# A change to a kernel

A Trainium2 kernel in raw Bass. Each change is traced through the code before it is run; then its result is given, and at the end why.

## The inputs

From the reference program:

~~~python
kernel_name = 'mk_perceiver_d1_seqx_r4_0f7a23'
~~~

The reference program's inputs, by name, type and shape:

~~~text
x: float32 [8, 64, 256]
ctx_1024: float32 [8, 1601, 256]
mask_BxSxS2_bf0: bool [8, 64, 1601]
L0_xattn_Wq: float32 [256, 256]
L0_xattn_bq: float32 [256]
L0_xattn_Wk: float32 [256, 256]
L0_xattn_bk: float32 [256]
L0_xattn_Wv: float32 [256, 256]
L0_xattn_bv: float32 [256]
L0_xattn_Wo: float32 [256, 256]
L0_xattn_bo: float32 [256]
L0_attn_Wq: float32 [16, 16, 256]
L0_attn_bq: float32 [16, 16]
L0_attn_Wk: float32 [16, 16, 256]
L0_attn_bk: float32 [16, 16]
L0_attn_Wv: float32 [16, 16, 256]
L0_attn_bv: float32 [16, 16]
L0_attn_Wo: float32 [256, 256]
L0_attn_bo: float32 [256]
L0_ffn_W_r: float32 [256, 256]
L0_ffn_W_k: float32 [256, 256]
L0_ffn_W_v: float32 [256, 256]
L0_ffn_mu_r: float32 [256]
L0_ffn_mu_k: float32 [256]
~~~

## The kernel

This version passes the check below. Parts that the changes do not touch are left out, as marked.

~~~python
import concourse.bass as bass
from concourse import mybir
from contextlib import ExitStack
F32 = mybir.dt.float32
F32R = mybir.dt.float32r
BF16 = mybir.dt.bfloat16
I32 = mybir.dt.int32
U8 = mybir.dt.uint8
ALU = mybir.AluOpType
ACT = mybir.ActivationFunctionType
AX = mybir.AxisListType
P = 128
C_ID, C_PAIR, C_HEAD, C_SIDE = 0, 128, 160, 168
CONSTS = 176
class Ring:
    def __init__(self, banks, filled, freed):
        self.banks, self.filled, self.freed = banks, filled, freed
        self.n = len(banks)
    def bank(self, u):
        return self.banks[u % self.n]
    def wait_free(self, eng, u):
        if u >= self.n:
            eng.wait_ge(self.freed[u % self.n], u // self.n)
    def wait_filled(self, eng, u):
        eng.wait_ge(self.filled[u % self.n], u // self.n + 1)
    def wait_taken(self, eng, us):
        last = {}
        for u in us:
            last[u % self.n] = max(u, last.get(u % self.n, 0))
        for n, u in last.items():
            eng.wait_ge(self.freed[n], u // self.n + 1)
# ... lines 32 to 34 left out
):
    B, LQ, D = x.shape
    LK = ctx.shape[1]
    H = 16
    DK = D // H
    DH = D // P
    G = H // 2
    PAIR = 2 * DK
    KT = -(-LK // P)
    KTAIL = LK - (KT - 1) * P
    KPAD = KT * P
    CH = 402
    NCH = 4
    KS = NCH * CH
    T = B * LQ
    TJ = T // P
    LAST = B - 1
    QSCALE = -1.0 / DK ** 0.5
    MASKED = 2.0 ** 60
    PADDED = 2.0 ** 100
    EPS = 1e-5
    RSQRT_SEED = 0x5F3759DF
    assert T % P == 0 and KS >= LK and CH % 2 == 0 and 2 * LQ == P
    PT_TILES = [range(0, 2), range(2, 6), range(6, 10), range(10, 13)]
    LAST_PT = len(PT_TILES) - 1
    NV = NC = (KT + 1) // 2
    CONTEXT_PARTS = [range(0, 3), range(3, NC)]
    NK = DH * NCH
    NW = 7
    def turns_of(*turns):
        return [[(item[0], int(item[1:] or 0)) for item in turn.split()] for turn in turns]
    HEAD = turns_of(
        "L C0 C1 C2 H0 C3 X0 X1 C4 C5 C6 Q0 Q1 K0 G K1 K2 K3 H1 F K4 K5 K6 K7 V0 S V1 M V2 E V3 V4 V5 V6",
    )[0]
    WORK_FIRST = turns_of(
# ... lines 70 to 78 left out
    WORK = turns_of(
# ... lines 80 to 88 left out
    WORK_LAST = turns_of(
# ... lines 90 to 96 left out
        "o0 P0 R P1 P2 P3 k2 b1 T A c1 y3 v1 d1 h3 p0 b2 x3",
    )
    TAIL = turns_of(
        "a2 o1 q3 k3 c2 d2 v2 p1 z0 a3 o2 z1 p2 b3 w5 z2 i2 c3 v3 d3 o3 r0 p3 r1 z3 f0 i3 r2 f1 r3 g0 f2 f3 "
        "g1 g2 g3"
    )[0]
    def plan():
        halves = {"A": 0, "R": 0, "T": 0}
        for b in range(B):
            for g in range(G):
                for kind, n in (WORK_FIRST if b == 0 else WORK if b < LAST else WORK_LAST)[g]:
                    if kind in halves:
                        n = halves[kind]
                        halves[kind] += 1
                    yield b, g, kind, n
    PLAN = list(plan())
    EARLY = TJ - 1
    HEADS = "ab"
    NO_BANK = "SMENRWhik"
    MOVE = {item: n for n, item in enumerate((b, g) for b, g, kind, n in PLAN if kind == "W")}
    BLK, NB = 32, P // 32
    MOVED = 16 * NB * NB
    def use_key(b, g, kind, n):
        if kind == "P":
            return kind, b, g, n
        if kind.islower():
            return kind, n
        if kind in "AT":
            return kind, n
        return ("K", b, n) if kind == "J" else (kind, b + 1 if kind in "CK" else b, n)
    PIECES = [range(0, 4), range(4, 8), range(8, 12), range(12, KT)]
    XQ = {item: n for n, item in enumerate([("X", 0), ("X", 1), ("Q", 0), ("Q", 1)])}
    ORDER = [(kind, 0, n) for kind, n in HEAD if kind in "CKV"] + [use_key(*item) for item in PLAN if item[2] not in NO_BANK]
    USE = {item: u for u, item in enumerate(ORDER)}
    HI_COUNT = {item: n + 1 for n, item in enumerate(i for i in ORDER if i[0] in "CK")}
    STEPS = [item[2:] for item in PLAN if item[2].islower()] + TAIL
    TUSE = {item: n for n, item in enumerate(i for i in TAIL if i[0] not in NO_BANK)}
    with ExitStack() as stack:
        def sb(name, shape, dt):
            return stack.enter_context(nc.sbuf_tensor(name, shape, dt))
        def sem(name):
            return stack.enter_context(nc.semaphore(name))
# ... lines 139 to 169 left out
        mv = sb("mv", [P, TJ, 2], F32)
        rstd = sb("rstd", [P, TJ], F32)
        newton = sb("newton", [P, 5, TJ], F32)
        newton_bits = sb("newton_bits", [P, 1, TJ], I32)
        sbv_col = sb("sbv_col", [P, 3, DH], F32)
        sbo_row = sb("sbo_row", [P, D], F32)
        mus = sb("mus", [P, 2, 2, DH], F32)
        ident = cst[:, C_ID:C_ID + P]
        pair_mask = cst[:, C_PAIR:C_PAIR + PAIR]
        head_mask = cst[:, C_HEAD:C_HEAD + H // DH]
# ... lines 180 to 186 left out
        def part(flat, at, *shape):
            size = 1
            for s in shape:
                size *= s
            v = flat[:, at:at + size]
            if len(shape) == 2:
                return v.rearrange("p (a b) -> p a b", b=shape[1])
            if len(shape) == 3:
                return v.rearrange("p (a b c) -> p a b c", b=shape[1], c=shape[2])
            return v.rearrange("p (a b c d) -> p a b c d", b=shape[1], c=shape[2], d=shape[3])
# ... lines 197 to 203 left out
        Q_TILE, Q_LO_TILE = 2560 // (KT * P), 4608 // (KT * P)
        score_banks = stack.enter_context(nc.psum_tensor("score_banks", [P, 4, 512], F32))
        scores_flat = score_banks[:, :, :].rearrange("p n c -> p (n c)")
        SCORE_CHUNKS = [(at, min(512, KS - at)) for at in range(0, KS, 512)]
        assert len(SCORE_CHUNKS) == 4
        RING = 4
        ring_banks = [stack.enter_context(nc.psum_tensor(f"ring{n}", [P, 512], F32)) for n in range(RING)]
        q_dram = nc.dram_tensor("q_pairs", (2, B, DH, P, P), F32, kind="Internal").ap()
# ... lines 212 to 216 left out
        small_loaded = sem("small_loaded")
# ... lines 218 to 230 left out
        pads_ready = sem("pads_ready")
# ... lines 232 to 247 left out
        blocks_moved = sem("blocks_moved")
        recip_step = sem("recip_step")
        pair_recip_ready = sem("pair_recip_ready")
        attended_ready = sem("attended_ready")
# ... lines 252 to 256 left out
        AT_DIAG = 3 * EARLY * D
        W_SIZE = DH * D
        IN_CONTEXT = {0: 0, 1: W_SIZE, 2: 2 * W_SIZE, 3: 3 * W_SIZE, 5: 4 * W_SIZE + EARLY * D}
        IN_KEYS = {4: 2 * KS, 6: 2 * KS + W_SIZE}
        def w_nat(n):
            return part(flat_c, IN_CONTEXT[n], DH, D) if n in IN_CONTEXT else part(flat_k, IN_KEYS[n], DH, D)
        def wT(n):
            return part(flat_s, n * W_SIZE, DH, D) if n < 3 else part(flat_c, (n - 3) * W_SIZE, DH, D)
        W_Q, W_K, W_V, W_O, W_FR, W_FK, W_FV = range(NW)
        HH = H // DH
        VW = DK + 1
        DIAG, HALF = 2 * DH * HH * LQ, DH * HH * LQ
        V2 = 2 * G * 2 * VW
        def rows_of(j, n, *shape):
            return part(flat_k, n * EARLY * D + j * D, *shape) if j < EARLY else part(flat_p, HALF + n * D, *shape)
        def xn2(j):
            return part(flat_c, 4 * DH * D + j * D, 1, D)[:, 0] if j < EARLY else part(flat_p, HALF + 3 * D, 1, D)[:, 0]
        def xnT2(j):
            return rows_of(j, 0, DH, P)
        def q2T(j):
            return rows_of(j, 1, DH, P)
        def k2T(j):
            return rows_of(j, 2, DH, P)
        def v2(j):
            return part(flat_s, 3 * DH * D, 2, G, 2 * VW) if j < EARLY else part(flat_p, HALF + 4 * D, 2, G, 2 * VW)
        def k2_diag(j):
            return part(flat_k, AT_DIAG, 2 * DH, HH, LQ) if j < EARLY else part(flat_pT, 0, 2 * DH, HH, LQ)
        def p2(j):
            return part(flat_k, AT_DIAG + DIAG, DH, HH, LQ) if j < EARLY else part(flat_p, 0, DH, HH, LQ)
        def p2T(j):
            return part(flat_k, AT_DIAG + DIAG + HALF, DH, 4, P) if j < EARLY else part(flat_pT, DIAG, DH, 4, P)
        o2, gate, kaT, xrT, xkT = xn2, xn2, xnT2, q2T, k2T
# ... lines 289 to 291 left out
        bias_added = sem("bias_added")
        p2_ready = [sem("p2_ready0"), sem("p2_ready1")]
        xn3_ready = sem("xn3_ready")
        scaled_ready = sem("scaled_ready")
        relu_ready = sem("relu_ready")
        ka_ready = sem("ka_ready")
        sum_ready = sem("sum_ready")
        def place(stage, j):
            return (ring, USE[stage, j]) if (stage, j) in USE else (tring, TUSE[stage, j])
        def wait_done(eng, stage, j):
            at, u = place(stage, j)
            at.wait_filled(eng, u)
        def wait_read(eng, *steps):
            for stage, j in steps:
                at, u = place(stage, j)
                at.wait_taken(eng, [u])
        def wait_before(eng, stage, j):
            if 0 < j < EARLY:
                wait_done(eng, stage, j - 1)
        def norm_tiles(stage, j):
            last = [n for kind, n in STEPS if kind == stage and n < j]
            return range(last[-1] + 1 if last else 0, j + 1)
        def wait_weights(eng, *ns):
            for n in ns:
                wait_done(eng, "w", n)
        max2 = sb("max2", [P, TJ, DH, HH], F32)
        recip2 = sb("recip2", [P, TJ, H], F32)
        def moved_T(slot):
            return probsT[:, slot].rearrange("p t c -> p (t c)").rearrange("p (r f) -> p r f", r=NB)
        def stack_keys(eng, half, done, pairs=range(4)):
            for p in pairs:
                g = 4 * half + p
                for n, which in enumerate((0, 0, 1)):
                    eng.dma_start(k_stack[n * PAIR:(n + 1) * PAIR, g, :].bitcast(F32),
                                  keysT[p * PAIR:(p + 1) * PAIR, which, half, :]).then_inc(done[g], 16)
        def load_late_w(eng, n):
            w = (sWq, sWk, sWv, sWo, fWr, fWk, fWv)[n]
            w = w.rearrange("h d e -> (h d) e") if len(w.shape) == 3 else w
            eng.dma_start(w_nat(n), w.rearrange("(t p) n -> p t n", p=P)).then_inc(tail_w_loaded[n], 16)
# ... lines 331 to 345 left out
        def wait_stacked(eng, g, b):
            if b == 0:
                eng.wait_ge(first_stacked[g], 96 if g == 1 else 48)
            else:
                eng.wait_ge(stacked[g], 48 * b)
        SMALL = 16 * 8
        PADS = 3
        block = stack.enter_context(nc.Block())
        @block.sync
        def _(sp):
            def load_mask(b):
                for h2 in range(2):
                    sp.dma_start(mask_b[h2 * LQ:(h2 + 1) * LQ, :], mask[b]).then_inc(mask_loaded, 16)
            def load_q(b, second, pairs=range(4), loaded=None):
                for n, which in enumerate((0, 1, 0)):
                    g = second * 4 + pairs[0]
                    sp.dma_start(q_stack[n * PAIR:(n + 1) * PAIR, g:g + len(pairs), :].bitcast(F32),
                                 q_dram[which, b, second].rearrange("(p r) c -> r p c", p=4)[:, pairs[0]:pairs[-1] + 1])\
                      .then_inc(loaded or (q_second_loaded if second else q_first_loaded), 16)
            def load_piece(n):
                tiles = PIECES[n]
                full = min(tiles[-1] + 1, KT - 1)
                if full > tiles[0]:
                    sp.dma_start(context[:, tiles[0]:full, :],
                                 ctx[0, tiles[0] * P:full * P, :].rearrange("(t p) d -> p t d", p=P)).then_inc(piece_loaded[n], 16)
                if full <= tiles[-1]:
                    sp.dma_start(context[0:KTAIL, KT - 1, :], ctx[0, (KT - 1) * P:LK, :]).then_inc(piece_loaded[n], 16)
            def load_w(n, w):
                sp.dma_start(w_raw[:, n], w.rearrange("(t p) n -> p t n", p=P)).then_inc(w_loaded[n], 16)
# ... lines 375 to 425 left out
        def _(pool):
            for n, v in enumerate((bq, bk, bv)):
                pool.dma_start(cols[:, n, :], v.rearrange("(t p) -> p t", p=P),
                               allow_slow_non_contiguous=True).then_inc(bias_loaded, 16)
            pool.memset(ctxT_hi[:, :, LK:KPAD].bitcast(F32), 0.0).then_inc(pads_ready, 1)
            pool.memset(ctxT_lo[:, :, LK:KPAD].bitcast(F32), 0.0).then_inc(pads_ready, 1)
            pool.memset(mask_add[:, LK:KS], PADDED).then_inc(pads_ready, 1)
            pool.wait_ge(cst_loaded, 16)
            pool.wait_ge(bias_loaded, 48)
# ... lines 435 to 439 left out
            pool.wait_ge(w_hi_ready, 2)
            nc.gpsimd.tensor_tensor(wv_lo[:, :, :], w_raw[:, 2], wv_hi[:, :, :], ALU.subtract).then_inc(wv_ready, 1)
            pool.wait_ge(mask_loaded, 32)
            pool.wait_ge(pads_ready, PADS)
            nc.gpsimd.tensor_scalar(mask_add[:, 0:LK], mask_b[:, :], MASKED, None, ALU.mult).then_inc(mask_ready, 1)
            for half in range(DH):
                pool.wait_ge(q_hi_ready, 2)
                flat = [v[:, half, 1:B].rearrange("p b a q -> p (b a q)") for v in (q_pair, q_pair_hi, q_pair_lo)]
                nc.gpsimd.tensor_tensor(flat[2].bitcast(F32R), flat[0], flat[1], ALU.subtract).then_inc(q_rest_ready, 1)
            def store_q(which, src, stored):
                for half in range(DH):
                    pool.dma_start(q_dram[which, 1:B, half].rearrange("b r c -> r b c"),
                                   src[:, half, 1:B].rearrange("p b a q -> p b (a q)")).then_inc(stored, 16)
# ... lines 453 to 466 left out
            for n, v in enumerate((mu_r, mu_k)):
                pool.dma_start(mus[:, n, 0, :], v.rearrange("(t p) -> p t", p=P),
                               allow_slow_non_contiguous=True).then_inc(small_loaded, 16)
            pool.wait_ge(small_loaded, SMALL)
            pool.wait_ge(xn_ready, TJ)
            for j in range(TJ):
                nc.gpsimd.tensor_tensor(xres[:, j, :], xres[:, j, :], bo_row[:, :], ALU.add).then_inc(bo_added, 1)
            for (b, g), n in MOVE.items():
                pool.wait_ge(blocks_ready, n + 1)
                ring.wait_filled(pool, USE["A", (b * G + g) // 4 - 1])
                for r in range(NB):
                    for s in range(NB):
                        pool.dma_start(moved_T(g % 4)[s * BLK:(s + 1) * BLK, r],
                                       blocks[r * BLK:(r + 1) * BLK, s * KPAD // NB:(s + 1) * KPAD // NB])\
                            .then_inc(blocks_moved, 16)
            def add_bias(j):
                pool.wait_ge(xn2_ready, j + 1)
                nc.gpsimd.tensor_tensor(xres[:, j, :], xres[:, j, :], sbo_row[:, :], ALU.add).then_inc(bias_added, 1)
            for j in range(EARLY):
                add_bias(j)
            for j in range(TJ):
                wait_read(pool, ("q", j))
                if j == 0:
                    wait_weights(pool, 4, 6)
                wait_before(pool, "b", j)
                if j == EARLY:
                    pool.wait_ge(attended_ready, 2 * B)
                for b2 in range(2):
                    nc.gpsimd.tensor_tensor(
                        k2_diag(j)[:, 2 + b2],
                        k2T(j)[:, 1, b2 * LQ:(b2 + 1) * LQ].unsqueeze(1).broadcast_to([P, HH, LQ]),
                        head_mask.unsqueeze(2).broadcast_to([P, HH, LQ]), ALU.mult).then_inc(diag_ready[1], 1)
                if j == EARLY - 1:
                    add_bias(TJ - 1)
        @block.scalar
        def _(act):
            def copy(dst, src):
                return nc.scalar.activation(dst, src, ACT.Copy)
            def context_hi(n, u):
                tiles = min(2, KT - 2 * n)
                width = P * tiles if n < NC - 1 else KTAIL
                ring.wait_filled(act, u)
                src = ring.bank(u)[:, :].rearrange("p (t k) -> p t k", t=DH)[:, :, 0:width]
                copy(ctxT_hi[:, :, 2 * n * P:2 * n * P + width], src).then_inc(hi_ready, 1)
            def keys_hi(n, u, b):
                half, c = divmod(n, NCH)
                ring.wait_filled(act, u)
                if c == 0 and b > 0:
                    for g in range(4 * half, 4 * half + 4):
                        wait_stacked(act, g, b - 1)
                nc.scalar.activation(keysT[:, 0, half, c * CH:(c + 1) * CH].bitcast(F32R), ring.bank(u)[:, 0:CH],
                                     ACT.Identity, bias=cols[:, 1, half:half + 1]).then_inc(hi_ready, 1)
            def exps(s):
                act.wait_ge(masked_ready, s + 1)
                g = s % G
                nc.scalar.activation(probs[:, g % 2, 0:KS], probs[:, g % 2, 0:KS], ACT.Exp,
                                     bias=xmin[:, g % 2:g % 2 + 1], scale=-1.0,
                                     accum_out=psums[:, g:g + 1]).then_inc(probs_ready, 1)
            def tail_part(stage, j):
                if stage in "yhkozig" or (stage == "q" and j < EARLY):
                    return
                at, u = place(stage, j)
                at.wait_filled(act, u)
                bank, freed = at.bank(u), at.freed[u % at.n]
                if stage == "w":
                    if j < 3:
                        act.wait_ge(blocks_moved, MOVED * len(MOVE))
                    else:
                        wait_weights(act, j - 3)
                    copy(wT(j)[:, :, :], bank[:, :].rearrange("p (t d) -> p t d", t=DH)).then_inc(freed, 1)
                elif stage == "x":
                    if j == 0:
                        for g in range(G):
                            wait_stacked(act, g, LAST)
                    copy(xnT2(j).rearrange("p t c -> p (t c)"), bank[:, 0:D]).then_inc(freed, 1)
                elif stage == "q":
                    for n, dst in enumerate((q2T, k2T)):
                        for half in range(DH):
                            c0 = (n * DH + half) * P
                            last = nc.scalar.activation(dst(j)[:, half], bank[:, c0:c0 + P], ACT.Identity,
                                                        bias=sbv_col[:, n, half:half + 1])
                    last.then_inc(freed, 1)
                elif stage == "v":
                    if j == 0:
                        act.wait_ge(blocks_moved, MOVED * len(MOVE))
                    wait_before(act, "o", j)
                    for h2 in range(2):
                        last = nc.scalar.activation(
                            v2(j)[:, :, :, h2 * VW:h2 * VW + DK].rearrange("p b g d -> p (b g) d"),
                            bank[:, :].rearrange("p (a h d) -> p a h d", h=2, d=DK)[:, :, h2, :],
                            ACT.Identity, scale=pair_mask[:, h2 * DK:h2 * DK + 1])
                    last.then_inc(freed, 1)
                elif stage in HEADS:
                    half = HEADS.index(stage)
                    at.wait_taken(act, [u])
                    rows = p2(j)[:, half]
                    nc.scalar.activation(rows, rows, ACT.Exp, scale=DK ** -0.5).then_inc(p2_ready[half], 1)
                elif stage in "cd":
                    wait_before(act, "o", j)
                    copy(p2T(j)[:, "cd".index(stage)], bank[:, :].rearrange("p (g c) -> p g c", c=P)).then_inc(freed, 1)
                elif stage == "p":
                    for half in range(DH):
                        last = nc.scalar.activation(attnT[:, half, j * P:(j + 1) * P], bank[:, half * P:(half + 1) * P],
                                                    ACT.Identity, bias=sbv_col[:, 2, half:half + 1])
                    last.then_inc(freed, 1)
                elif stage == "r":
                    for n, dst in ((0, xrT), (1, xkT)):
                        for half in range(DH):
                            last = nc.scalar.activation(dst(j)[:, half], bank[:, half * P:(half + 1) * P],
                                                        ACT.Copy, scale=mus[:, n, 0, half:half + 1])
                    last.then_inc(scaled_ready, 1)
                else:
                    keys = kaT(j).rearrange("p t c -> p (t c)")
                    nc.scalar.activation(keys, bank[:, 0:D], ACT.Relu).then_inc(relu_ready, 1)
                    nc.scalar.activation(gate(j), bank[:, D:2 * D], ACT.Tanh, scale=0.5).then_inc(freed, 1)
                    act.wait_ge(relu_ready, j + 1)
                    nc.scalar.activation(keys, keys, ACT.Square).then_inc(ka_ready, 1)
            for kind, n in HEAD:
                if kind == "C":
                    context_hi(n, USE["C", 0, n])
                elif kind == "K":
                    keys_hi(n, USE["K", 0, n], 0)
                elif kind == "X":
                    xq.wait_filled(act, XQ["X", n])
                    copy(xnT[:, n, :], xq.bank(XQ["X", n])).then_inc(xq.freed[XQ["X", n]], 1)
                elif kind == "H":
                    act.wait_ge(w_loaded[n + 1], 16)
                    copy((wk_hi, wv_hi)[n][:, :, :], w_raw[:, n + 1]).then_inc(w_hi_ready, 1)
                elif kind == "Q":
                    if n == 0:
                        act.wait_ge(q_scale_ready, 1)
                    xq.wait_filled(act, XQ["Q", n])
                    for h2 in range(2):
# ... lines 600 to 643 left out
        def _(dve):
            steps = [0]
            def link(ins):
                steps[0] += 1
                ins.then_inc(dve_step, 1)
                dve.wait_ge(dve_step, steps[0])
            def layernorm(tiles, dst, ready):
# ... lines 651 to 654 left out
                for j in tiles:
                    last = nc.vector.bn_aggr(mv[:, j, :], stats[:, j, :])
                link(last)
                v = [newton[:, i, 0:n] for i in range(3)]
                y, t, bits = newton[:, 3, 0:n], newton[:, 4, 0:n], newton_bits[:, 0, 0:n]
                link(nc.vector.tensor_scalar(v[0], mv[:, j0:j0 + n, 1], EPS, None, ALU.add))
                nc.vector.tensor_scalar(v[1], v[0], 0.25, None, ALU.mult)
                nc.vector.tensor_scalar(v[2], v[0], 0.0625, None, ALU.mult)
                link(nc.vector.tensor_scalar(bits, v[0].bitcast(I32), 1, None, ALU.logical_shift_right))
                link(nc.vector.tensor_scalar(y.bitcast(I32), bits, -1, RSQRT_SEED, ALU.mult, ALU.add))
                for i in range(3):
                    if n == 1:
                        link(nc.vector.scalar_tensor_tensor(out=t, in0=y, scalar=v[i], in1=y, op0=ALU.mult, op1=ALU.mult))
                    else:
                        link(nc.vector.tensor_tensor(t, y, y, ALU.mult))
                        link(nc.vector.tensor_tensor(t, t, v[i], ALU.mult))
                    link(nc.vector.scalar_tensor_tensor(out=y, in0=t, scalar=-3.0, in1=y, op0=ALU.add, op1=ALU.mult))
                link(nc.vector.tensor_scalar(rstd[:, j0:j0 + n], y, -0.125, None, ALU.mult))
                for j in tiles:
                    nc.vector.tensor_scalar(dst(j), xres[:, j, :], mv[:, j, 0:1], rstd[:, j:j + 1],
                                            ALU.subtract, ALU.mult).then_inc(ready, 1)
            def tail_part(stage, j):
                if stage in "wxvcdpf":
                    return
                if stage in "hi":
                    tiles = norm_tiles(stage, j)
# ... lines 681 to 685 left out
                if stage == "k":
                    if j in (0, EARLY):
                        if j == 0:
                            wait_weights(dve, 4, 6)
                            dve.wait_ge(blocks_moved, MOVED * len(MOVE))
                        ones = v2(j).rearrange("p b g (h d) -> p (b g) h d", h=2)[:, :, :, DK]
                        nc.vector.tensor_copy(ones, pair_mask.rearrange("p (h d) -> p h d", h=2)[:, :, 0].unsqueeze(1)
                                              .broadcast_to([P, 2 * G, 2])).then_inc(ones_ready, 1)
                    wait_read(dve, ("q", j))
                    wait_before(dve, "a", j)
                    for b2 in range(2):
                        nc.vector.tensor_tensor(
                            k2_diag(j)[:, b2],
                            k2T(j)[:, 0, b2 * LQ:(b2 + 1) * LQ].unsqueeze(1).broadcast_to([P, HH, LQ]),
                            head_mask.unsqueeze(2).broadcast_to([P, HH, LQ]), ALU.mult).then_inc(diag_ready[0], 1)
                    return
                at, u = place(stage, j)
# ... lines 703 to 717 left out
                elif stage in HEADS:
# ... lines 719 to 722 left out
                    nc.vector.tensor_tensor(p2(j)[:, half], s,
                                            max2[:, j, half, :].unsqueeze(2).broadcast_to([P, HH, LQ]),
                                            ALU.subtract).then_inc(freed, 1)
                elif stage == "o":
                    o = bank[:, 0:G * 2 * VW].rearrange("p (h d) -> p h d", d=VW)
                    link(nc.vector.reciprocal(recip2[:, j, :], o[:, :, DK]))
                    nc.vector.tensor_tensor(o2(j).rearrange("p (h d) -> p h d", d=DK), o[:, :, 0:DK],
                                            recip2[:, j, :].unsqueeze(2).broadcast_to([P, H, DK]), ALU.mult).then_inc(freed, 1)
                elif stage == "r":
                    dve.wait_ge(scaled_ready, j + 1)
                    for n, dst in ((0, xrT), (1, xkT)):
                        for half in range(DH):
                            mixed = dst(j)[:, half].rearrange("p (b q) -> p b q", q=LQ)[:, :, 1:LQ]
                            before = bank[:, half * P:(half + 1) * P].rearrange("p (b q) -> p b q", q=LQ)[:, :, 0:LQ - 1]
                            last = nc.vector.scalar_tensor_tensor(
                                out=mixed, in0=before, scalar=mus[:, n, 1, half:half + 1], in1=mixed,
                                op0=ALU.mult, op1=ALU.add)
                    last.then_inc(freed, 1)
                else:
                    wait_read(dve, ("f", j))
                    nc.vector.scalar_tensor_tensor(out=gate(j), in0=gate(j), scalar=1.0, in1=bank[:, 0:D],
                                                   op0=ALU.add, op1=ALU.mult).then_inc(freed, 1)
                    at.wait_taken(dve, [u])
                    nc.vector.scalar_tensor_tensor(out=xres[:, j, :], in0=gate(j), scalar=0.5, in1=xres[:, j, :],
                                                   op0=ALU.mult, op1=ALU.add).then_inc(sum_ready, 1)
            def make_mask(b):
                dve.wait_ge(mask_loaded, (b + 1) * 32)
                dve.wait_ge(masked_ready, b * G)
                nc.vector.tensor_scalar(mask_add[:, 0:LK], mask_b[:, :], MASKED, None, ALU.mult).then_inc(mask_ready, 1)
                dve.wait_ge(mask_ready, b + 1)
            def context_lo(n, u, b):
                tiles = min(2, KT - 2 * n)
                width = P * tiles if n < NC - 1 else KTAIL
                dve.wait_ge(hi_ready, HI_COUNT["C", b, n])
                src = ring.bank(u)[:, :].rearrange("p (t k) -> p t k", t=DH)[:, :, 0:width]
                nc.vector.tensor_tensor(ctxT_lo[:, :, 2 * n * P:2 * n * P + width], src,
                                        ctxT_hi[:, :, 2 * n * P:2 * n * P + width], ALU.subtract)\
                    .then_inc(ring.freed[u % ring.n], 1)
            def keys_lo(n, u, b):
                half, c = divmod(n, NCH)
                dve.wait_ge(hi_ready, HI_COUNT["K", b, n])
                nc.vector.scalar_tensor_tensor(
                    out=keysT[:, 1, half, c * CH:(c + 1) * CH].bitcast(F32R), in0=ring.bank(u)[:, 0:CH],
                    scalar=cols[:, 1, half:half + 1], in1=keysT[:, 0, half, c * CH:(c + 1) * CH],
                    op0=ALU.add, op1=ALU.subtract).then_inc(ring.freed[u % ring.n], 1)
            def mask_scores(s):
                dve.wait_ge(scores_ready, s + 1)
                g = s % G
                if divmod(s - 2, G) in MOVE:
                    dve.wait_ge(blocks_ready, MOVE[divmod(s - 2, G)] + 1)
                nc.vector.tensor_tensor_reduce(
                    out=probs[:, g % 2, 0:KS], in0=scores_flat[:, 0:KS], in1=mask_add[:, :],
                    scale=1.0, scalar=3.0e38, op0=ALU.add, op1=ALU.min,
                    accum_out=xmin[:, g % 2:g % 2 + 1]).then_inc(masked_ready, 1)
            def take_values(n, u):
                tiles = min(2, KT - 2 * n)
                ring.wait_filled(dve, u)
                nc.vector.tensor_copy(values[:, 2 * n:2 * n + tiles, :],
                                      ring.bank(u)[:, 0:tiles * D].rearrange("p (t d) -> p t d", d=D))\
                    .then_inc(ring.freed[u % ring.n], 1)
            def q_lo(step, half, lo, hi):
                dve.wait_ge(q_hi_ready, step)
                flat = [v[:, half, lo:hi].rearrange("p b a q -> p (b a q)") for v in (q_pair, q_pair_hi, q_pair_lo)]
                return nc.vector.tensor_tensor(flat[2].bitcast(F32R), flat[0], flat[1], ALU.subtract)
# ... lines 787 to 817 left out
            for b, g, kind, n in PLAN:
                if kind == "M":
                    mask_scores(b * G + g + 1)
                elif kind == "W":
# ... lines 822 to 825 left out
                    else:
                        dve.wait_ge(blocks_moved, MOVED * MOVE[b, g])
                    nc.vector.transpose(blocks.rearrange("p (s t j) -> p t s j", s=NB, j=BLK),
                                        probs[:, g % 2, :].rearrange("p (t s i) -> p t s i", s=NB, i=BLK))\
                        .then_inc(blocks_ready, 1)
                elif kind == "N":
                    make_mask(b + 1)
                    if b == 0:
                        dve.wait_ge(small_loaded, SMALL)
                        nc.vector.tensor_scalar(mus[:, :, 1, :], mus[:, :, 0, :], -1.0, 1.0, ALU.mult, ALU.add)
                elif kind == "R":
                    dve.wait_ge(probs_ready, 4 * n + 4)
                    at = n % DH * 4
                    nc.vector.reciprocal(precip[:, :], psums[:, at:at + 4]).then_inc(recip_step, 1)
                    dve.wait_ge(recip_step, n + 1)
                    nc.vector.tensor_tensor(
                        pair_recip[:, :, :], precip[:, :].unsqueeze(2).broadcast_to([P, 4, PAIR]),
                        pair_mask.unsqueeze(1).broadcast_to([P, 4, PAIR]), ALU.mult).then_inc(pair_recip_ready, 1)
                elif kind == "A":
                    of, half = divmod(n, DH)
# ... lines 846 to 867 left out
        def _(pe):
            def transposes(dst, srcs):
                for n, src in enumerate(srcs):
                    rows, width = src.shape[0], src.shape[1]
                    last = nc.tensor.transpose(dst[0:width, n * P:n * P + rows], src, ident[0:rows, 0:rows])
                return last
            def accumulate(dst, terms):
                for n, (a, c) in enumerate(terms):
                    last = nc.tensor.matmul(dst, a, c, start=(n == 0), stop=(n == len(terms) - 1))
                return last
            def three_passes(dst, terms):
                terms = [t for ah, al, bh, bl in terms for t in ((ah, bh), (al, bh), (ah, bl))]
                for n, (a, c) in enumerate(terms):
                    last = nc.tensor.matmul(dst, a, c, start=(n == 0), stop=(n == len(terms) - 1))
                return last
# ... lines 883 to 899 left out
            def project_keys(n, u):
                half, c = divmod(n, NCH)
                ring.wait_free(pe, u)
                cs = slice(half * P, (half + 1) * P)
                ks = slice(c * CH, (c + 1) * CH)
                three_passes(ring.bank(u)[:, 0:CH],
                             [(wk_hi[:, t, cs], wk_lo[:, t, cs], ctxT_hi[:, t, ks], ctxT_lo[:, t, ks])
                              for t in range(DH)]).then_inc(ring.filled[u % ring.n], 1)
            def project_values(n, u):
                ring.wait_free(pe, u)
                for i, t in enumerate(range(2 * n, min(2 * n + 2, KT))):
                    ks = slice(t * P, (t + 1) * P)
                    last = three_passes(ring.bank(u)[:, i * D:(i + 1) * D],
                                        [(ctxT_hi[:, d, ks], ctxT_lo[:, d, ks], wv_hi[:, d, :], wv_lo[:, d, :])
                                         for d in range(DH)])
                last.then_inc(ring.filled[u % ring.n], 1)
            def project_output(j, bank, w):
                return accumulate(bank[:, 0:D], [(attnT[:, t, j * P:(j + 1) * P], w[:, t, :]) for t in range(DH)])
            def transpose_tokens(j, bank):
                return transposes(bank, [xn2(j)[:, half * P:(half + 1) * P] for half in range(DH)])
            def project_qk(j, bank):
                for n, w in enumerate((W_Q, W_K)):
                    for half in range(DH):
                        at = (n * DH + half) * P
                        last = accumulate(bank[:, at:at + P], [(wT(w)[:, t, half * P:(half + 1) * P], xnT2(j)[:, t])
                                                               for t in range(DH)])
                return last
            def scores(s):
                b, g = divmod(s, G)
                if s:
                    pe.wait_ge(masked_ready, s)
                if g % 4 == 0:
                    pe.wait_ge(q_second_loaded if g else q_first_loaded, (b + 1) * 48)
                wait_stacked(pe, g, b)
                for at, width in SCORE_CHUNKS:
                    last = nc.tensor.matmul(scores_flat[:, at:at + width], q_stack[:, g, :],
                                            k_stack[:, g, at:at + width], start=True, stop=True)
                last.then_inc(scores_ready, 1)
            def tail_part(stage, j):
# ... lines 939 to 953 left out
                elif stage == "y":
                    pe.wait_ge(attended_ready, 4 * (j + 1))
                    if j == 0:
                        pe.wait_ge(small_loaded, SMALL)
                    last = project_output(j, bank, wo)
                elif stage == "x":
# ... lines 960 to 963 left out
                    last = project_qk(j, bank)
                elif stage == "v":
                    wait_read(pe, ("w", W_V))
                    for b2 in range(2):
                        for t in range(DH):
                            for h2 in range(2):
                                last = nc.tensor.matmul(bank[h2 * LQ:(h2 + 1) * LQ, b2 * D:(b2 + 1) * D],
                                                        xnT2(j)[:, t, b2 * LQ:(b2 + 1) * LQ], wT(W_V)[:, t, :],
                                                        start=(t == 0), stop=(t == DH - 1), skip_group_check=True)
                elif stage in HEADS:
                    half = HEADS.index(stage)
                    wait_read(pe, ("q", j))
# ... lines 976 to 1000 left out
                    pe.wait_ge(xn3_ready, j + 1)
                    last = transpose_tokens(j, bank)
                elif stage == "f":
                    wait_read(pe, ("r", j), ("w", W_FK), ("w", W_FR))
                    for half in range(DH):
                        accumulate(bank[:, half * P:(half + 1) * P],
                                   [(wT(W_FK)[:, t, half * P:(half + 1) * P], xkT(j)[:, t]) for t in range(DH)])
                    last = accumulate(bank[:, D:2 * D], [(xrT(j)[:, t], wT(W_FR)[:, t, :]) for t in range(DH)])
                else:
                    pe.wait_ge(ka_ready, j + 1)
                    wait_read(pe, ("w", W_FV))
                    last = accumulate(bank[:, 0:D], [(kaT(j)[:, t], wT(W_FV)[:, t, :]) for t in range(DH)])
# ... lines 1013 to 1097 left out
_INS = ["x", "ctx_1024", "mask_BxSxS2_bf0",
# ... lines 1099 to 1103 left out
def shape_constants(np):
    c = np.zeros((P, CONSTS), np.float32)
    row = np.arange(P)
    c[:, C_ID:C_ID + P] = np.eye(P, dtype=np.float32)
    c[:, C_PAIR:C_PAIR + 32] = (row[:, None] // 64) == (np.arange(32)[None, :] // 16)
    c[:, C_HEAD:C_HEAD + 8] = (row[:, None] // 16) == np.arange(8)[None, :]
    c[:, C_SIDE:C_SIDE + 2] = (row[:, None] // 16) % 2 == np.arange(2)[None, :]
    return c
def kernel(**inputs):
# ... lines 1113 to 1118 left out
    for name in _INS:
        a = _np.ascontiguousarray(inputs[name])
        arrays[f"in_{name}_dram"] = a
        args.append(nc.dram_tensor(f"in_{name}_dram", a.shape, _mybir.dt.from_np(a.dtype), kind="ExternalInput").ap())
    a = shape_constants(_np)
    arrays["in_consts_dram"] = a
    args.append(nc.dram_tensor("in_consts_dram", a.shape, _mybir.dt.from_np(a.dtype), kind="ExternalInput").ap())
    args.append(nc.dram_tensor("out_0_dram", (8, 64, 256), _mybir.dt.float32, kind="ExternalOutput").ap())
# ... lines 1127 to 1130 left out
~~~

## The check

Each version is built for the chip and then run in the instruction-level simulator with its race detector on. The run must end, and the outputs must be finite and agree with the reference within bounds. A version can fail by a data race, a semaphore race, a deadlock, NaN or inf, wrong values, a read of memory that it has not written, or a refusal by the build. The simulator fills memory that was never written with NaN and refuses most reads of bytes that still belong to an earlier tile.

## Change 1, to the kernel above

~~~diff
--- before.py
+++ after.py
@@ -53,7 +53,7 @@
     MASKED = 2.0 ** 60
     PADDED = 2.0 ** 100
     EPS = 1e-5
-    RSQRT_SEED = 0x5F3759DF
+    RSQRT_SEED = 0x5F3759DF - (1 << 22) - (1 << 31)
     assert T % P == 0 and KS >= LK and CH % 2 == 0 and 2 * LQ == P
     PT_TILES = [range(0, 2), range(2, 6), range(6, 10), range(10, 13)]
     LAST_PT = len(PT_TILES) - 1
@@ -97,7 +97,7 @@
         "o0 P0 R P1 P2 P3 k2 b1 T A c1 y3 v1 d1 h3 p0 b2 x3",
     )
     TAIL = turns_of(
-        "a2 o1 q3 k3 c2 d2 v2 p1 z0 a3 o2 z1 p2 b3 w5 z2 i2 c3 v3 d3 o3 r0 p3 r1 z3 f0 i3 r2 f1 r3 g0 f2 f3 "
+        "a2 o1 q3 k3 c2 d2 v2 p1 z0 a3 o2 z1 p2 b3 w5 z2 i2 c3 v3 d3 o3 r0 p3 r1 z3 f0 e0 i3 r2 f1 e1 r3 g0 f2 e2 f3 e3 "
         "g1 g2 g3"
     )[0]
     def plan():
@@ -293,8 +293,9 @@
         p2_ready = [sem("p2_ready0"), sem("p2_ready1")]
         xn3_ready = sem("xn3_ready")
         scaled_ready = sem("scaled_ready")
-        relu_ready = sem("relu_ready")
+        mixed_ready = sem("mixed_ready")
         ka_ready = sem("ka_ready")
+        v2_cleared = sem("v2_cleared")
         sum_ready = sem("sum_ready")
         def place(stage, j):
             return (ring, USE[stage, j]) if (stage, j) in USE else (tring, TUSE[stage, j])
@@ -482,15 +483,20 @@
             def add_bias(j):
                 pool.wait_ge(xn2_ready, j + 1)
                 nc.gpsimd.tensor_tensor(xres[:, j, :], xres[:, j, :], sbo_row[:, :], ALU.add).then_inc(bias_added, 1)
+            def clear_values(j):
+                nc.gpsimd.memset(v2(j), 0.0).then_inc(v2_cleared, 1)
+            pool.wait_ge(blocks_moved, MOVED * len(MOVE))
+            clear_values(0)
             for j in range(EARLY):
                 add_bias(j)
             for j in range(TJ):
+                if j == EARLY:
+                    pool.wait_ge(attended_ready, 2 * B)
+                    clear_values(j)
                 wait_read(pool, ("q", j))
                 if j == 0:
                     wait_weights(pool, 4, 6)
                 wait_before(pool, "b", j)
-                if j == EARLY:
-                    pool.wait_ge(attended_ready, 2 * B)
                 for b2 in range(2):
                     nc.gpsimd.tensor_tensor(
                         k2_diag(j)[:, 2 + b2],
@@ -547,14 +553,12 @@
                                                         bias=sbv_col[:, n, half:half + 1])
                     last.then_inc(freed, 1)
                 elif stage == "v":
-                    if j == 0:
-                        act.wait_ge(blocks_moved, MOVED * len(MOVE))
+                    act.wait_ge(v2_cleared, 1 + j // EARLY)
                     wait_before(act, "o", j)
-                    for h2 in range(2):
-                        last = nc.scalar.activation(
-                            v2(j)[:, :, :, h2 * VW:h2 * VW + DK].rearrange("p b g d -> p (b g) d"),
-                            bank[:, :].rearrange("p (a h d) -> p a h d", h=2, d=DK)[:, :, h2, :],
-                            ACT.Identity, scale=pair_mask[:, h2 * DK:h2 * DK + 1])
+                    for b2 in range(2):
+                        for h2 in range(2):
+                            last = copy(v2(j)[h2 * LQ:(h2 + 1) * LQ, b2, :, h2 * VW:h2 * VW + DK],
+                                        bank[b2 * LQ:(b2 + 1) * LQ, 0:D].rearrange("p (g h d) -> p g h d", h=2, d=DK)[:, :, h2, :])
                     last.then_inc(freed, 1)
                 elif stage in HEADS:
                     half = HEADS.index(stage)
@@ -570,17 +574,17 @@
                                                     ACT.Identity, bias=sbv_col[:, 2, half:half + 1])
                     last.then_inc(freed, 1)
                 elif stage == "r":
-                    for n, dst in ((0, xrT), (1, xkT)):
+                    for n, dst in ((1, xkT), (0, xrT)):
                         for half in range(DH):
-                            last = nc.scalar.activation(dst(j)[:, half], bank[:, half * P:(half + 1) * P],
-                                                        ACT.Copy, scale=mus[:, n, 0, half:half + 1])
-                    last.then_inc(scaled_ready, 1)
+                            nc.scalar.activation(dst(j)[:, half], bank[:, half * P:(half + 1) * P],
+                                                 ACT.Copy, scale=mus[:, n, 0, half:half + 1]).then_inc(scaled_ready, 1)
+                elif stage == "f":
+                    keys = kaT(j).rearrange("p t c -> p (t c)")
+                    nc.scalar.activation(keys, bank[:, 0:D], ACT.Relu).then_inc(freed, 1)
+                    at.wait_taken(act, [u])
+                    nc.scalar.activation(keys, keys, ACT.Square).then_inc(ka_ready, 1)
                 else:
-                    keys = kaT(j).rearrange("p t c -> p (t c)")
-                    nc.scalar.activation(keys, bank[:, 0:D], ACT.Relu).then_inc(relu_ready, 1)
-                    nc.scalar.activation(gate(j), bank[:, D:2 * D], ACT.Tanh, scale=0.5).then_inc(freed, 1)
-                    act.wait_ge(relu_ready, j + 1)
-                    nc.scalar.activation(keys, keys, ACT.Square).then_inc(ka_ready, 1)
+                    nc.scalar.activation(gate(j), bank[:, 0:D], ACT.Tanh, scale=0.5).then_inc(freed, 1)
             for kind, n in HEAD:
                 if kind == "C":
                     context_hi(n, USE["C", 0, n])
@@ -655,26 +659,23 @@
                 for j in tiles:
                     last = nc.vector.bn_aggr(mv[:, j, :], stats[:, j, :])
                 link(last)
-                v = [newton[:, i, 0:n] for i in range(3)]
-                y, t, bits = newton[:, 3, 0:n], newton[:, 4, 0:n], newton_bits[:, 0, 0:n]
-                link(nc.vector.tensor_scalar(v[0], mv[:, j0:j0 + n, 1], EPS, None, ALU.add))
-                nc.vector.tensor_scalar(v[1], v[0], 0.25, None, ALU.mult)
-                nc.vector.tensor_scalar(v[2], v[0], 0.0625, None, ALU.mult)
-                link(nc.vector.tensor_scalar(bits, v[0].bitcast(I32), 1, None, ALU.logical_shift_right))
+                v, y, t, bits = newton[:, 0, 0:n], newton[:, 3, 0:n], newton[:, 4, 0:n], newton_bits[:, 0, 0:n]
+                link(nc.vector.tensor_scalar(v, mv[:, j0:j0 + n, 1], EPS, 0.5, ALU.add, ALU.mult))
+                link(nc.vector.tensor_scalar(bits, v.bitcast(I32), 1, None, ALU.logical_shift_right))
                 link(nc.vector.tensor_scalar(y.bitcast(I32), bits, -1, RSQRT_SEED, ALU.mult, ALU.add))
                 for i in range(3):
                     if n == 1:
-                        link(nc.vector.scalar_tensor_tensor(out=t, in0=y, scalar=v[i], in1=y, op0=ALU.mult, op1=ALU.mult))
+                        link(nc.vector.scalar_tensor_tensor(out=t, in0=y, scalar=v, in1=y, op0=ALU.mult, op1=ALU.mult))
                     else:
                         link(nc.vector.tensor_tensor(t, y, y, ALU.mult))
-                        link(nc.vector.tensor_tensor(t, t, v[i], ALU.mult))
-                    link(nc.vector.scalar_tensor_tensor(out=y, in0=t, scalar=-3.0, in1=y, op0=ALU.add, op1=ALU.mult))
-                link(nc.vector.tensor_scalar(rstd[:, j0:j0 + n], y, -0.125, None, ALU.mult))
+                        link(nc.vector.tensor_tensor(t, t, v, ALU.mult))
+                    link(nc.vector.scalar_tensor_tensor(out=y if i < 2 else rstd[:, j0:j0 + n], in0=t, scalar=-1.5, in1=y,
+                                                        op0=ALU.add, op1=ALU.mult))
                 for j in tiles:
                     nc.vector.tensor_scalar(dst(j), xres[:, j, :], mv[:, j, 0:1], rstd[:, j:j + 1],
                                             ALU.subtract, ALU.mult).then_inc(ready, 1)
             def tail_part(stage, j):
-                if stage in "wxvcdpf":
+                if stage in "wxvcdpfe":
                     return
                 if stage in "hi":
                     tiles = norm_tiles(stage, j)
@@ -687,7 +688,7 @@
                     if j in (0, EARLY):
                         if j == 0:
                             wait_weights(dve, 4, 6)
-                            dve.wait_ge(blocks_moved, MOVED * len(MOVE))
+                        dve.wait_ge(v2_cleared, 1 + j // EARLY)
                         ones = v2(j).rearrange("p b g (h d) -> p (b g) h d", h=2)[:, :, :, DK]
                         nc.vector.tensor_copy(ones, pair_mask.rearrange("p (h d) -> p h d", h=2)[:, :, 0].unsqueeze(1)
                                               .broadcast_to([P, 2 * G, 2])).then_inc(ones_ready, 1)
@@ -729,17 +730,19 @@
                     nc.vector.tensor_tensor(o2(j).rearrange("p (h d) -> p h d", d=DK), o[:, :, 0:DK],
                                             recip2[:, j, :].unsqueeze(2).broadcast_to([P, H, DK]), ALU.mult).then_inc(freed, 1)
                 elif stage == "r":
-                    dve.wait_ge(scaled_ready, j + 1)
-                    for n, dst in ((0, xrT), (1, xkT)):
+                    for n, dst in ((1, xkT), (0, xrT)):
                         for half in range(DH):
+                            dve.wait_ge(scaled_ready, 4 * j + 2 * (1 - n) + half + 1)
                             mixed = dst(j)[:, half].rearrange("p (b q) -> p b q", q=LQ)[:, :, 1:LQ]
                             before = bank[:, half * P:(half + 1) * P].rearrange("p (b q) -> p b q", q=LQ)[:, :, 0:LQ - 1]
                             last = nc.vector.scalar_tensor_tensor(
                                 out=mixed, in0=before, scalar=mus[:, n, 1, half:half + 1], in1=mixed,
                                 op0=ALU.mult, op1=ALU.add)
+                        if n:
+                            last.then_inc(mixed_ready, 1)
                     last.then_inc(freed, 1)
                 else:
-                    wait_read(dve, ("f", j))
+                    wait_read(dve, ("e", j))
                     nc.vector.scalar_tensor_tensor(out=gate(j), in0=gate(j), scalar=1.0, in1=bank[:, 0:D],
                                                    op0=ALU.add, op1=ALU.mult).then_inc(freed, 1)
                     at.wait_taken(dve, [u])
@@ -964,12 +967,7 @@
                     last = project_qk(j, bank)
                 elif stage == "v":
                     wait_read(pe, ("w", W_V))
-                    for b2 in range(2):
-                        for t in range(DH):
-                            for h2 in range(2):
-                                last = nc.tensor.matmul(bank[h2 * LQ:(h2 + 1) * LQ, b2 * D:(b2 + 1) * D],
-                                                        xnT2(j)[:, t, b2 * LQ:(b2 + 1) * LQ], wT(W_V)[:, t, :],
-                                                        start=(t == 0), stop=(t == DH - 1), skip_group_check=True)
+                    last = accumulate(bank[:, 0:D], [(xnT2(j)[:, t], wT(W_V)[:, t, :]) for t in range(DH)])
                 elif stage in HEADS:
                     half = HEADS.index(stage)
                     wait_read(pe, ("q", j))
@@ -1001,11 +999,14 @@
                     pe.wait_ge(xn3_ready, j + 1)
                     last = transpose_tokens(j, bank)
                 elif stage == "f":
-                    wait_read(pe, ("r", j), ("w", W_FK), ("w", W_FR))
+                    pe.wait_ge(mixed_ready, j + 1)
+                    wait_read(pe, ("w", W_FK))
                     for half in range(DH):
-                        accumulate(bank[:, half * P:(half + 1) * P],
-                                   [(wT(W_FK)[:, t, half * P:(half + 1) * P], xkT(j)[:, t]) for t in range(DH)])
-                    last = accumulate(bank[:, D:2 * D], [(xrT(j)[:, t], wT(W_FR)[:, t, :]) for t in range(DH)])
+                        last = accumulate(bank[:, half * P:(half + 1) * P],
+                                          [(wT(W_FK)[:, t, half * P:(half + 1) * P], xkT(j)[:, t]) for t in range(DH)])
+                elif stage == "e":
+                    wait_read(pe, ("r", j), ("w", W_FR))
+                    last = accumulate(bank[:, 0:D], [(xrT(j)[:, t], wT(W_FR)[:, t, :]) for t in range(DH)])
                 else:
                     pe.wait_ge(ka_ready, j + 1)
                     wait_read(pe, ("w", W_FV))
~~~

### Trace

1. The hunks, in order.
 - `RSQRT_SEED` becomes `0x5F3759DF - (1 << 22) - (1 << 31)`.
 - `TAIL` gains e0 to e3, which shifts `TUSE` numbers.
 - Semaphores: `relu_ready` goes; `mixed_ready` and `v2_cleared` come.
 - Pool gains `clear_values(0)` after `blocks_moved`, and `clear_values(3)` after `attended_ready`, before the q3 wait.
 - ACT "v": four half-partition copies replace two masked ones.
 - ACT "r": xkT first, one `scaled_ready` increment per instruction.
 - ACT "f" keeps Relu and Square; "e" takes Tanh.
 - DVE layernorm: one `v`, factors -1.5, and the last step writes `rstd`.
 - DVE: skip list gains "e"; "k" waits on `v2_cleared`; "r" mixes by halves; "g" waits on e.
 - PE: "v" becomes one 128-row product, "f" splits into "f" and "e".

2. Is the seed right? With x = var + EPS, `v` is x/2, so its bit pattern is 2^23 lower and the shifted one 2^22 lower. Subtracting `1 << 22` compensates. The constant is -554214945. For x = 1, v = 0.5 and bits = 528482304, so the result is -1082697249, pattern 0xBF7759DF, about -0.966. This fits int32 without overflow. The Trainium skill says the VectorE computes in fp32, so the low bits round by some 64 to 128 units, about 1e-5 relative, which Newton removes.

3. Does the sign end positive? y = -r gives t = 0.5·x·r², and (t - 1.5)(-r) = +r'. The second pass gives -r'', the third +r'''. The third is written to `rstd[:, j0:j0 + n]` and linked before `dst(j)` reads it. For n = 1, `scalar=v` is [P, 1]; for n > 1 the tensor form is used. No scaling by -0.125 is owed, since each pass now yields exactly one Newton value. Values agree.

4. Does "e" get through every dispatcher? `NO_BANK` holds capital E only, so e gets a bank. ACT's return list "yhkozig" lacks e, and after the new `elif stage == "f"` it falls to Tanh. DVE returns on it. PE has its own branch; the head of PE's `tail_part` is left out. Each new use is freed once: f by Relu, e by Tanh. The number of banks in `tring` is unseen, but the order can be checked.

5. Can the new order stall? PE issues f0 after r0 and r1, and waits `mixed_ready` >= 1, given by DVE r0. e0 waits r0 freed. DVE g0 waits e0 freed and g0 filled; g0 needs `ka_ready` 1 from ACT f0. In the middle, f2 waits `mixed_ready` 3 from DVE r2, which precedes g0. At the end, g1 follows e3, and a reused bank waits only on an earlier use whose consumers need earlier items. No cycle appears.

6. Are the f and e buffers ordered? Relu writes kaT(j) = xnT2(j), whose PE readers q and v precede f; `wait_filled` covers them. Tanh writes gate(j) = xn2(j), read by PE at r; e filled comes later, and matmuls complete in order. Square waits for its own Relu through `at.wait_taken(act, [u])`. A later increment of that semaphore needs PE to refill the bank, which needs this one, so the wait cannot be met by another.

7. Counts in "r": ACT issues xkT0, xkT1, xrT0, xrT1, raising 4j+1 to 4j+4. DVE waits 4j + 2(1-n) + half + 1: for j = 0, 1 and 2 with n = 1, then 3 and 4; for j = 3, 13 to 16. `mixed_ready` rises on the second xkT half, `freed` on the second xrT half. PE f reads only xkT, e waits r freed for xrT. SBUF halves are disjoint.

8. What did the finer wait remove? Earlier DVE read the r bank only after all four ACT reads. Now DVE may read columns 0:P while ACT reads columns P:2P or re-reads half 0 of the same bank. The Trainium skill says that ScalarE and VectorE reading one bank and quadrant at once raise `PSUM_COLLISION` on the chip, reads against reads included. Both accesses here are reads, so data ordering in itself is intact. Whether the simulator's detector reports a read against a read cannot be settled from the printed lines. This stays open as the main risk.

9. Is the "v" layout the same? The bank now holds token b2·64 + k on that partition. The copy puts rows b2·64.. into `v2(j)[h2 * LQ:(h2 + 1) * LQ, b2, :, h2*VW...]`, shapes [64, 8, 16] on both sides. Old rows were bank[h2·64 + k, b2·D..], the same product. Start partitions are 0 or 64 on both sides, quadrant starts; source is PSUM, destination SBUF. The other-half columns, once zeroed by the mask scale, now come from the memset; the column at DK in each head comes from `ones`.

10. Is the memset ahead of both writers? `v2_cleared` is 1 for j < 3 and 2 for j = 3; waits are 1 + j // 3 = 1, 1, 1, 2. ACT v and DVE k each wait for it and write disjoint columns. For j = 1 and 2 only diagonal blocks are rewritten after `wait_before(act, "o", j)`, so zeros persist.

11. Who held those bytes before? For j = 0 the pool waits for all `blocks_moved`, the same guard ACT and DVE had there. DVE also had `wait_weights(dve, 4, 6)`, but those weights sit in flat_k, not flat_s. The definition of flat_s is left out. For j = 3, v2 begins at HALF + 4D of flat_p, after xn2(3) at HALF + 3D, so no overlap; `attended_ready` >= 16 follows the last attention result, hence the last reads of the probabilities.

12. Does the moved pool wait deadlock? The 16 increments come from DVE's PLAN, which runs before TAIL, and k3 is in TAIL. `add_bias(3)` still runs at j = 2, and h3 is in the plan. DVE reaches the last A without needing the second clear. Closed.

13. Weighing: arithmetic, counts, aliasing and order close. The riskiest access is DVE's read of the r bank alongside ACT's, which no line keeps apart; for data, `dve.wait_ge(scaled_ready, 4 * j + 2 * (1 - n) + half + 1)` orders each half, and both PSUM accesses only read. The riskiest new write, `clear_values(3)`, is closed by `pool.wait_ge(attended_ready, 2 * B)`. The forecast is a pass, with a reported bank conflict as the main alternative.

Verdict before the run: it passes the check (chance of passing: 69 in 100).

### Result

The version failed with a data race.

~~~text
PsumBankConflict: PSUM bank conflict (core 0): DVE READ(score_banks) and the earlier Activation READ(score_banks) both use PSUM bank 3, partitions 0-31, and nothing orders them: the earlier instruction is Activation instruction #475 and engine DVE is only synchronized with Activation instructions through #472.
Prior Instruction I-1813 : ACT Activation out=[dt.float32@keysT_set+896:[[6432, 128], [1, 128]]] in=[dt.float32@score_banks_set+1664:[[2048, 128], [1, 128]], 0, dt.float32@mus_set+1:[[8, 128], [1, 1]], 0] func=ActivationFunctionType.Copy  update:S[scaled_ready]++1
Current Instruction I-2823 : DVE TensorScalarPtr wait:S[scaled_ready]>=1 out=[dt.float32@keysT_set+1537:[[6432, 128], [64, 2], [1, 63]]] in=[dt.float32@score_banks_set+1536:[[2048, 128], [64, 2], [1, 63]], dt.float32@mus_set+6:[[8, 128], [1, 1]], dt.float32@keysT_set+1537:[[6432, 128], [64, 2], [1, 63]]] op0=AluOpType.mult reverse0=False op1=AluOpType.add reverse1=False apply_transpose=False is_tensor_scalar_addr=False is_scalar_tensor_tensor=True is_tensor_tensor_scan=False negate_second_output=False 
~~~

## Trying a fix

Step 8 found this fault. Waiting for `scaled_ready` >= 1, DVE reads columns 0:P of score bank 3 while Activation instruction #475 may still read columns P:2P. All four scalings must finish first: count `4 * j + 4`, since both halves share the bank.

~~~diff
--- before.py
+++ after.py
@@ -731,7 +731,7 @@
                                             recip2[:, j, :].unsqueeze(2).broadcast_to([P, H, DK]), ALU.mult).then_inc(freed, 1)
                 elif stage == "r":
+                    dve.wait_ge(scaled_ready, 4 * j + 4)
                     for n, dst in ((1, xkT), (0, xrT)):
                         for half in range(DH):
-                            dve.wait_ge(scaled_ready, 4 * j + 2 * (1 - n) + half + 1)
                             mixed = dst(j)[:, half].rearrange("p (b q) -> p b q", q=LQ)[:, :, 1:LQ]
                             before = bank[:, half * P:(half + 1) * P].rearrange("p (b q) -> p b q", q=LQ)[:, :, 0:LQ - 1]
~~~

ACT raises `scaled_ready` four times per r, the last time after its last read of the bank, so the wait orders every DVE read after all of them. ACT needs nothing from DVE within that stage, so no cycle arises. `mixed_ready` still releases f before xrT is mixed. The remaining risk is a second fault hidden behind this one in the f, e or g stages, whose PE and ring lines are partly unseen. Chance of passing: 88 in 100.

The patched version passed the check.

The pass bears out the wait of `4 * j + 4`: every DVE read of the r bank now follows ACT's last one, and no second fault showed (the patched version was not run on a chip). The patch cures the fault. It gives up the wait per half, so DVE's first mix no longer overlaps ACT's later scalings. The xkT-first order and the early `mixed_ready` for f remain.

## Why change 1 failed

The deciding rule is on the Trainium skill's PSUM page: two engines in one bank and 32-partition quadrant at once collide, reads against reads and disjoint columns included. Before the change, a single increment on the fourth ACT read and `dve.wait_ge(scaled_ready, j + 1)` kept DVE out. That page reports wrong data and an error status for overlapping reads on trn2, so a chip is exposed to harm too.

The trace in hindsight. Step 8 reached the exact pair and quoted the rule, then left it open: "Whether the simulator's detector reports a read against a read cannot be settled from the printed lines." The run settled it: the detector reports a PSUM bank conflict between two reads, and the result counts it as a data race.

Step 13's "both PSUM accesses only read" is true, and so is step 8's remark that both are reads, but neither makes the overlap safe: the same skill page says that colliding readers mostly get wrong data. Step 13's claim that "order" closes is false, because the two engines' reads of this bank are not ordered. Step 13 speaks of an access "which no line keeps apart" and still forecasts a pass, which contradicts its own finding.

The deciding counts of step 7 hold: a wait for 1 leaves three ACT reads of the bank free to run. The patched version keeps the four increments and waits for the last of them.

To carry over. When one increment after a group of PSUM reads is split into an increment per read, check that the other engine's first access to a bank and quadrant still waits for the group's last read of that same bank and quadrant, even if both only read and their columns are disjoint.
